# A change to a kernel

A Trainium2 kernel in raw Bass. Each change is traced through the code before it is run; then its result is given, and at the end why.

## The inputs

From the reference program:

~~~python
kernel_name = 'mk_seq_preln_d1_jaxref_r4_46033b'
_drawn_inputs = setup_inputs
def setup_inputs(seed: int=0):
    np.random.seed(seed)
    _w = jnp.asarray
    def _L0_attn_setup():
        import jax, jax.numpy as jnp
        import numpy as np
        D = 512
        H = 16
        HD = D // H
        key = jax.random.key(seed)
        k1, k2, k3 = jax.random.split(key, 3)
        x = jax.random.normal(k1, (2, 512, D), dtype=jnp.float32)
        Wqkv = jax.random.normal(k2, (D, 3 * D), dtype=jnp.float32) * D ** (-0.5)
        Wo = jax.random.normal(k3, (D, D), dtype=jnp.float32) * D ** (-0.5)
        return {'x': x, 'Wqkv': Wqkv, 'Wo': Wo}
    _L0_attn_in = _L0_attn_setup()
    def _L0_ffn_setup():
        import jax, jax.numpy as jnp
        import numpy as np
        D_MODEL = 512
        HIDDEN = int(2 * D_MODEL * 4 / 3)
        def ternary_quant(w):
            s = jnp.mean(jnp.abs(w))
            q = jnp.clip(jnp.round(w / s), -1.0, 1.0) * s
            return w + jax.lax.stop_gradient(q - w)
        key = jax.random.key(seed)
        k0, k1, k2, k3 = jax.random.split(key, 4)
        x = jax.random.normal(k0, (4, 1024, D_MODEL), dtype=jnp.float32)
        std_in = 1.0 / np.sqrt(D_MODEL)
        std_h = 1.0 / np.sqrt(HIDDEN)
        w1 = jax.random.uniform(k1, (HIDDEN, D_MODEL), jnp.float32, -std_in, std_in)
        w3 = jax.random.uniform(k2, (HIDDEN, D_MODEL), jnp.float32, -std_in, std_in)
        w2 = jax.random.uniform(k3, (D_MODEL, HIDDEN), jnp.float32, -std_h, std_h)
        return {'x': x, 'w1': w1, 'w3': w3, 'w2': w2}
    _L0_ffn_in = _L0_ffn_setup()
    _d = {'L0_attn_x': _L0_attn_in['x'], 'L0_attn_Wqkv': _L0_attn_in['Wqkv'], 'L0_attn_Wo': _L0_attn_in['Wo'], 'L0_ffn_w1': _L0_ffn_in['w1'], 'L0_ffn_w3': _L0_ffn_in['w3'], 'L0_ffn_w2': _L0_ffn_in['w2']}
    _x0 = _d['L0_attn_x']
    _d['L0_attn_x'] = jax.random.normal(jax.random.fold_in(jax.random.key(seed), 1), (4, 512, 512), dtype=_x0.dtype)
    del _x0
    return _d
def setup_inputs(seed=0):
    import zlib
    import numpy as np
    out = dict(_drawn_inputs(seed))
    spreads = {}
    factors = {}
    for name, (base, spread) in spreads.items():
        noise = np.random.default_rng([zlib.crc32(name.encode()), seed]).standard_normal(out[name].shape)
        drawn = base * np.exp(spread * noise) if base else spread * noise
        out[name] = jnp.asarray(drawn.astype(out[name].dtype))
    for name, factor in factors.items():
        out[name] = (out[name] * factor).astype(out[name].dtype)
    return out
~~~

## The kernel

This version passes the check below. Parts that the changes do not touch are left out, as marked.

~~~python
from contextlib import ExitStack
import concourse.bass as bass
from concourse import mybir
F32 = mybir.dt.float32
F16 = mybir.dt.float16
ACT = mybir.ActivationFunctionType
ALU = mybir.AluOpType
AX_X = mybir.AxisListType.X
AX_XY = mybir.AxisListType.XY
P = 128
D = 512
S = 512
BATCHES = 4
HD = 32
HEADS = D // HD
HG = P // HD
GROUPS = HEADS // HG
SLOTS = BATCHES * GROUPS
KC = D // P
ST = S // P
HIDDEN = int(2 * D * 4 / 3)
HC = -(-HIDDEN // P)
HLAST = HIDDEN - (HC - 1) * P
EPS = 1e-5
NORM_SCALE = 16.0
WEIGHT_TOP = 64.0
QK_SHRINK = 1.0 / 128
V_SHRINK = 1.0 / 16
MAX_UNIT = 32768.0
MASK = -1e30
LOWEST = -3e38
ROUND = 1.5 * 2.0 ** 23
G_SHRINK = 1.0 / 4096
NW = 4
WARM = 4
STACKS = 3
STACK_ROWS = {"q": ("hi", "lo", "hi"), "k": ("hi", "hi", "lo")}
UNITS = []
# ... lines 39 to 43 left out
NU = len(UNITS)
PIECES = NU // 2
BEFORE = [sum(len(unit) for unit in UNITS[:u]) for u in range(NU + 1)]
NP = BEFORE[NU]
SELECTS = 6
ADDS = 6
ADDING = 0
WEIGHTS = ("w1", "w3", "w2")
PARTS = 4
PIECE = {"w1": HC, "w3": HC, "w2": ST}
TURNED = HC * P
TURNS = {"w1": (range(0, 4), range(4, 8), range(8, HC)), "w3": (range(0, 4), range(4, 8), range(8, HC)),
         "w2": tuple(range(c, c + 1) for c in range(ST))}
def part(m, j):
    if m == "w2":
        return j, j + 1, HIDDEN
    return 3 * j, min(HC, 3 * j + 3), D
def chunks_under(m, j):
    _, end, cols = part(m, j)
    return -(-end * cols // D)
ORDERS = {
# ... lines 65 to 122 left out
        lin:3,0 gate:3,1 lin:3,1 gate:3,2 lin:3,2 gate:3,3 lin:3,3 gate:3,4 lin:3,4 gate:3,5 lin:3,5 gate:3,6
        lin:3,6 gate:3,7 lin:3,7 gate:3,8 lin:3,8 gate:3,9 lin:3,9 gate:3,10 lin:3,10
    """,
    "dve": """
        pad:w1 stats_x:0,0-3 top_part:0-1 xt:0,0 top_part:2-3 xt:0,1 top_turn:qk xt:0,2-3 split:0 top_v
        split:1-3 q:0 top_turn:v k:0 weight_mean:w1 split:8 stats_x:1,0 wo_max q:1 scores:0,0 k:1 split:4
        scores:0,1 split:5-7 scores:0,2 stats_x:1,1 xt:1,0 top_turn:wo scores:0,3 k:2 q:2 scores:0,4 pad:w3
        wo_split max_row:0 scores:1,0 xt:1,1 scores:1,1 q:3 scores:1,2-4 stats_x:1,2 max_row:1 scores:2,0-1 k:3
        weight_mean:w3 stats_x:1,3 scores:2,2 xt:1,2 scores:2,3 xt:1,3 scores:2,4 normalise:0,0 max_row:2
        scores:3,0 normalise:0,1 q:4 scores:3,1 stats_x:2,0 scores:3,2 k:4 stats_x:2,1 scores:3,3-4
        normalise:1,0-1 k:5 max_row:3 scores:4,0 q:5 xt:2,0 scores:4,1-2 xt:2,1 q:6 normalise:2,0 scores:4,3
        normalise:2,1 scores:4,4 q:7 max_row:4 scores:5,0 k:6 weight_mean:w2 scores:5,1-2 normalise:3,0
        stats_x:2,2 normalise:3,1 stats_x:2,3 scores:5,3 xt:2,2 scores:5,4 k:7 max_row:5 scores:6,0 xt:2,3
        scores:6,1 project:0,0 stats_y:0,0 scores:6,2 norm_y:0,0 project:0,1 stats_y:0,1 scores:6,3 norm_y:0,1
        yt:0,0 stats_x:3,0 yt:0,1 project:0,2-3 stats_y:0,2 scores:6,4 norm_y:0,2 stats_y:0,3 normalise:4,0
        yt:0,2 norm_y:0,3 normalise:4,1 yt:0,3 max_row:6 q:8 scores:7,0 k:8 scores:7,1-2 q:9 gate:0,0 lin:0,0
        scores:7,3 gate:0,1 scores:7,4 max_row:7 lin:0,1 gate:0,2 lin:0,2 scores:8,0 normalise:5,0-1 gate:0,3
        lin:0,3 scores:8,1 gate:0,4 q:10 scores:8,2 lin:0,4 stats_x:3,1 gate:0,5 lin:0,5 k:9 gate:0,6 scores:8,3
        normalise:6,0-1 lin:0,6 scores:8,4 gate:0,7 max_row:8 scores:9,0 lin:0,7 scores:9,1-2 gate:0,8 k:10
        lin:0,8 scores:9,3 gate:0,9 lin:0,9 gate:0,10 lin:0,10 scores:9,4 normalise:7,0-1 q:11 max_row:9 k:11
        down:0,0 xt:3,0 scores:10,0-1 down:0,1 xt:3,1 project:1,0 stats_x:3,2 stats_y:1,0 norm_y:1,0 scores:10,2
        yt:1,0 project:1,1 down:0,2 stats_x:3,3 stats_y:1,1 down:0,3 xt:3,2-3 scores:10,3 norm_y:1,1 project:1,2
        yt:1,1 stats_y:1,2 project:1,3 stats_y:1,3 norm_y:1,2 normalise:8,0 norm_y:1,3 yt:1,2 normalise:8,1
        yt:1,3 q:12 scores:10,4 max_row:10 k:12 scores:11,0 q:13 gate:1,0 lin:1,0 scores:11,1 gate:1,1 lin:1,1
        scores:11,2 normalise:9,0 gate:1,2 normalise:9,1 q:14 lin:1,2 k:13 scores:11,3 gate:1,3 lin:1,3
        scores:11,4 max_row:11 gate:1,4 lin:1,4 scores:12,0 gate:1,5 lin:1,5 scores:12,1 k:14 gate:1,6 lin:1,6
        scores:12,2-3 normalise:10,0-1 scores:12,4 gate:1,7 lin:1,7 gate:1,8 k:15 max_row:12 lin:1,8 gate:1,9
        scores:13,0 lin:1,9 q:15 scores:13,1 gate:1,10 lin:1,10 scores:13,2-3 normalise:11,0 down:1,0
        scores:13,4 normalise:11,1 max_row:13 scores:14,0 down:1,1-2 project:2,0 scores:14,1 stats_y:2,0
        scores:14,2-3 project:2,1 stats_y:2,1 norm_y:2,0 down:1,3 yt:2,0 scores:14,4 norm_y:2,1 project:2,2
        stats_y:2,2 project:2,3 norm_y:2,2 yt:2,1 max_row:14 yt:2,2 stats_y:2,3 norm_y:2,3 scores:15,0-1 yt:2,3
        normalise:12,0-1 gate:2,0 lin:2,0 scores:15,2 gate:2,1 lin:2,1 gate:2,2 lin:2,2 gate:2,3 scores:15,3
        normalise:13,0 lin:2,3 normalise:13,1 gate:2,4 scores:15,4 lin:2,4 gate:2,5 max_row:15 lin:2,5 gate:2,6
        lin:2,6 normalise:14,0-1 gate:2,7 lin:2,7 gate:2,8 lin:2,8 gate:2,9 lin:2,9 gate:2,10 lin:2,10
        normalise:15,0-1 down:2,0-1 project:3,0 stats_y:3,0 norm_y:3,0 project:3,1 stats_y:3,1 yt:3,0
        project:3,2 norm_y:3,1 stats_y:3,2 yt:3,1 project:3,3 norm_y:3,2 stats_y:3,3 yt:3,2 norm_y:3,3 yt:3,3
        down:2,2-3 gate:3,0 lin:3,0 gate:3,1 lin:3,1 gate:3,2 lin:3,2 gate:3,3 lin:3,3 gate:3,4 lin:3,4 gate:3,5
        lin:3,5 gate:3,6 lin:3,6 gate:3,7 lin:3,7 gate:3,8 lin:3,8 gate:3,9 lin:3,9 gate:3,10 lin:3,10
        down:3,0-3
    """,
    "pe": """
        xt:0,0 warm:0 xt:0,1-3 top_turn:qk warm:1-2 q:0 top_turn:v k:0 weight_mean:w1 q:1 k:1 v:0,0 scores:0,0
        v:0,1 scores:0,1 top_turn:wo q:2 scores:0,2 k:2 scores:0,3 v:0,2 scores:0,4 q:3 max_row:0 v:0,3
        scores:1,0 k:3 probs:0,0 scores:1,1 probs:0,1 scores:1,2 probs:0,2 scores:1,3 probs:0,3 scores:1,4
        probs:0,4 max_row:1 scores:2,0-1 warm:3 weight_mean:w3 scores:2,2 values:0 scores:2,3 sums:0 probs:1,0
        scores:2,4 probs:1,1-2 max_row:2 scores:3,0 probs:1,3 q:4 probs:1,4 scores:3,1 k:4 scores:3,2 values:1
        sums:1 probs:2,0 scores:3,3 probs:2,1 scores:3,4 probs:2,2 k:5 probs:2,3 q:5 probs:2,4 max_row:3
        scores:4,0 q:6 scores:4,1 values:2 scores:4,2 sums:2 probs:3,0 scores:4,3 probs:3,1-2 q:7 probs:3,3
        scores:4,4 probs:3,4 k:6 weight_mean:w2 max_row:4 scores:5,0 values:3 scores:5,1 sums:3 scores:5,2
        probs:4,0 k:7 probs:4,1 v:1,0 scores:5,3 probs:4,2 v:1,1 scores:5,4 v:1,2 max_row:5 scores:6,0 v:1,3
        scores:6,1 project:0,0 probs:4,3 scores:6,2 project:0,1 scores:6,3 probs:4,4 project:0,2 scores:6,4
        project:0,3 values:4 sums:4 probs:5,0 q:8 probs:5,1 k:8 probs:5,2 max_row:6 scores:7,0 q:9 scores:7,1
        probs:5,3 gate:0,0 probs:5,4 scores:7,2 lin:0,0 scores:7,3 gate:0,1 lin:0,1 scores:7,4 gate:0,2
        max_row:7 lin:0,2 values:5 scores:8,0 sums:5 probs:6,0 gate:0,3 probs:6,1 lin:0,3 scores:8,1 probs:6,2
        gate:0,4 q:10 lin:0,4 probs:6,3 scores:8,2 gate:0,5 probs:6,4 lin:0,5 gate:0,6 k:9 values:6 scores:8,3
        sums:6 lin:0,6 probs:7,0 gate:0,7 scores:8,4 probs:7,1 lin:0,7 probs:7,2 max_row:8 scores:9,0 gate:0,8
        probs:7,3 k:10 scores:9,1 probs:7,4 lin:0,8 scores:9,2 gate:0,9 scores:9,3 lin:0,9 gate:0,10 lin:0,10
        values:7 scores:9,4 sums:7 q:11 v:2,0 probs:8,0 max_row:9 v:2,1 k:11 probs:8,1 v:2,2 down:0,0
        scores:10,0 v:2,3 down:0,1 scores:10,1 project:1,0 scores:10,2 probs:8,2 down:0,2 probs:8,3 project:1,1
        down:0,3 scores:10,3 probs:8,4 project:1,2-3 values:8 scores:10,4 sums:8 probs:9,0 q:12 probs:9,1 k:12
        probs:9,2 q:13 probs:9,3 max_row:10 scores:11,0 gate:1,0 lin:1,0 probs:9,4 scores:11,1 gate:1,1 lin:1,1
        gate:1,2 values:9 scores:11,2 sums:9 probs:10,0 k:13 scores:11,3 q:14 lin:1,2 probs:10,1 gate:1,3
        probs:10,2 lin:1,3 probs:10,3 scores:11,4 gate:1,4 probs:10,4 max_row:11 lin:1,4 scores:12,0 gate:1,5
        lin:1,5 gate:1,6 k:14 scores:12,1 lin:1,6 scores:12,2 values:10 scores:12,3 sums:10 probs:11,0 gate:1,7
        scores:12,4 probs:11,1 lin:1,7 probs:11,2 gate:1,8 k:15 max_row:12 probs:11,3 lin:1,8 scores:13,0
        gate:1,9 q:15 probs:11,4 lin:1,9 gate:1,10 scores:13,1 lin:1,10 values:11 scores:13,2 sums:11 probs:12,0
        scores:13,3 down:1,0 probs:12,1 scores:13,4 down:1,1 max_row:13 probs:12,2 scores:14,0 down:1,2
        probs:12,3 project:2,0 scores:14,1 v:3,0 probs:12,4 scores:14,2 project:2,1 scores:14,3 down:1,3
        scores:14,4 project:2,2 max_row:14 scores:15,0 project:2,3 v:3,1-3 scores:15,1 values:12 scores:15,2
        sums:12 probs:13,0 gate:2,0 probs:13,1 lin:2,0 probs:13,2 gate:2,1 probs:13,3 lin:2,1 probs:13,4
        gate:2,2 lin:2,2 gate:2,3 values:13 scores:15,3 sums:13 probs:14,0 lin:2,3 probs:14,1 gate:2,4
        scores:15,4 probs:14,2 lin:2,4 probs:14,3 gate:2,5 probs:14,4 max_row:15 lin:2,5 gate:2,6 lin:2,6
        values:14 sums:14 probs:15,0 gate:2,7 probs:15,1 lin:2,7 probs:15,2 gate:2,8 lin:2,8 probs:15,3 gate:2,9
        probs:15,4 lin:2,9 gate:2,10 values:15 lin:2,10 sums:15 down:2,0-1 project:3,0-3 down:2,2-3 gate:3,0
        lin:3,0 gate:3,1 lin:3,1 gate:3,2 lin:3,2 gate:3,3 lin:3,3 gate:3,4 lin:3,4 gate:3,5 lin:3,5 gate:3,6
        lin:3,6 gate:3,7 lin:3,7 gate:3,8 lin:3,8 gate:3,9 lin:3,9 gate:3,10 lin:3,10 down:3,0-3
    """,
}
def steps_of(text):
    out = []
    for token in text.split():
        kind, _, names = token.partition(":")
        first, _, last = names.partition("-")
        names = [int(n) if n.isdigit() else n for n in first.split(",") if n]
        for n in range(int(last) - names[-1] + 1 if last else 1):
            out.append((kind, *names[:-1], names[-1] + n) if last else (kind, *names))
    return out
ORDER = {engine: steps_of(text) for engine, text in ORDERS.items()}
def numbered(engine, *kinds):
    return {step: n for n, step in enumerate(s for s in ORDER[engine] if s[0] in kinds)}
WORK = numbered("pe", "top_turn", "weight_mean", "xt", "q", "k", "v", "max_row", "project", "gate", "lin", "down", "sums", "values")
HALF = numbered("act", "xt", "yt", "q", "k", "max_row")
SPLIT = numbered("act", "split", "wo_split")
BORROWED = {step: next(s for s in ORDER["pe"][n:] if s in WORK)
            for n, step in enumerate(ORDER["pe"]) if step[0] == "warm"}
def bank_of(step):
    return WORK[step] % NW
def turn_of(step):
    return WORK[step] // NW + 1
TOPS = ("qk", "v", "wo")
def split_columns(j):
    if j == 2 * GROUPS:
        return slice(2 * D, 3 * D)
    g, k = divmod(j, 2)
    return slice(k * D + g * P, k * D + (g + 1) * P)
def build(nc, x, wqkv, wo, w1, w3, w2, out):
# ... lines 229 to 233 left out
    with ExitStack() as ctx:
        def sb(name, shape, dt):
            return ctx.enter_context(nc.sbuf_tensor(name, shape, dt))
        def psum(name, shape, dt):
            return ctx.enter_context(nc.psum_tensor(name, shape, dt))
        def sem(name):
            return ctx.enter_context(nc.semaphore(name))
# ... lines 241 to 263 left out
        spill = {key: nc.dram_tensor("_".join(key) + "_spill", [SLOTS, P, S], F16, kind="Internal").ap() for key in half}
# ... lines 265 to 268 left out
        early = sb("early", [P, NU * 512 + HG * (S - P)], F32)
        probs = early[:, 0:NU * 512].rearrange("p (u n) -> p u n", u=NU)
# ... lines 271 to 280 left out
        RAW = HC * D
# ... lines 282 to 296 left out
        def residual(b, i):
            return probs[:, i, :] if b == BATCHES - 1 else x_res[:, i, :]
        def x_rows(b, i):
            return wide["x"][i % 2] if b else first_rows[i]
        def tiles_turned(n, b, i):
            return 16 * (2 * (b - (n == "x")) + i // 2 + 1)
        def all_turned(engine, n, b):
            for i in (ST - 2, ST - 1):
                engine.wait_ge(rows_turned[n][i % 2], tiles_turned(n, b, i))
        def chunk_views(m, c):
            if m == "w2":
                return raw_down[:, c, :], nat[:, c * TURNED:c * TURNED + HIDDEN]
            if m == "w1":
                return raw[m][:, c * D:(c + 1) * D], nat_first[:, c * D:(c + 1) * D]
            return raw[m][:, c * D:(c + 1) * D], nat[:, c * D:(c + 1) * D]
        def raw_part(m, j):
            a, z, cols = part(m, j)
            return raw[m][:, a * cols:z * cols]
        def scalar(i, n=1):
            return scalars[:, i:i + n]
# ... lines 317 to 347 left out
        prob_full = sem("prob_full")
        prob_free = sem("prob_free")
        selected = sem("selected")
        added_done = sem("added_done")
# ... lines 352 to 378 left out
        ternary_done = sem("ternary_done")
        def full(engine, step):
            engine.wait_ge(work_full[bank_of(step)], turn_of(step))
        def emptied(engine, step):
            engine.wait_ge(work_free[bank_of(step)], turn_of(step))
        block = ctx.enter_context(nc.Block())
        @block.sync
        def _(sp):
            def weight_rows(m, j):
                a, z, _ = part(m, j)
                if j == PARTS - 1:
                    sp.wait_ge(pad_zeroed, 1 + (m != "w1"))
                whole = min(z, HC - 1)
                sp.dma_start(raw_rows[m][:, a:whole, :],
                             w_dram[m][a * P:whole * P, :].rearrange("(c p) n -> p c n", p=P)).then_inc(raw_loaded[j], 16)
                if z == HC:
                    sp.dma_start(raw_rows[m][0:HLAST, HC - 1, :], w_dram[m][(HC - 1) * P:HIDDEN, :]).then_inc(raw_loaded[j], 16)
# ... lines 396 to 403 left out
            def x_load(b, i):
                if b == 1:
                    for j in (i, i + 1):
                        if i < 2:
                            full(sp, ("xt", 0, j))
                if b > 1 or i > 1:
                    before = (b, i - 2) if i > 1 else (b - 1, i + 2)
                    sp.wait_ge(rows_turned["x"][i % 2], tiles_turned("x", *before))
                sp.dma_start(x_rows(b, i), x_v[b, :, i, :]).then_inc(x_loaded[i], 16)
            def turn_rows(step):
                kind, b, i = step
                n = kind[0]
                if kind == "xt":
                    if b > 1:
                        last = b - 2 if b == 2 else b - 1
                        for used in [(m, GROUPS * last + GROUPS - 1) for m in "qk"] + [("v", last, j) for j in range(ST)]:
                            full(sp, used)
                    sp.wait_ge(rows_split[n], ST * (b - 1) + i + 1)
                else:
                    if b:
                        full(sp, ("gate", b - 1, HC - 1))
                        full(sp, ("lin", b - 1, HC - 1))
                    else:
                        sp.wait_ge(turned["w2"], 16 * len(TURNS["w2"]))
# ... lines 428 to 430 left out
            def spill_halves(step):
                n, s = step
                emptied(sp, step)
                for part_ in ("hi", "lo"):
                    sp.dma_start(spill[n, part_][s], half[n, part_][:]).then_inc(spilled[n, part_], 16)
            def stack(s):
                if s >= STACKS:
                    sp.wait_ge(prob_full, NU * (s - STACKS + 1))
                else:
                    sp.wait_ge(unit_rows_set, s + 1)
                for n, stacks in (("q", q_stack), ("k", k_stack)):
                    for part_ in ("hi", "lo"):
                        sp.wait_ge(spilled[n, part_], 16 * (s + 1))
                        for j in [j for j, at in enumerate(STACK_ROWS[n]) if at == part_]:
                            sp.dma_start(stacks[s % STACKS][j * HD:(j + 1) * HD, :, :],
                                         spill[n, part_][s].rearrange("(h d) s -> d h s", h=HG)).then_inc(stacked[n][s % STACKS], 16)
            def max_row(step):
                s = step[1]
                emptied(sp, step)
                for j, src in enumerate((max_hi, max_lo)):
                    dst = q_stack[s % STACKS][3 * HD + j:3 * HD + j + 1, :, :].rearrange("o h (t q) -> o (h t) q", q=P)
                    sp.dma_start(dst, src[:]).then_inc(max_placed[s % STACKS], 16)
            def down(step):
                _, b, i = step
                emptied(sp, step)
                sp.dma_start(out_v[b, :, i, :], residual(b, i)).then_inc(out_stored[i], 16)
            def res_load(b, i):
                if b == BATCHES - 1:
                    full(sp, ("sums", SLOTS - 1))
                elif b:
                    sp.wait_ge(out_stored[i], 16 * b)
                else:
                    for used in [(m, 2 * GROUPS - 1) for m in "qk"] + [("v", 1, j) for j in range(ST)]:
                        full(sp, used)
                sp.dma_start(residual(b, i), x_v[b, :, i, :]).then_inc(res_loaded[i], 16)
            def weight_load(m, j):
                if m == "w3":
                    if j == 0:
                        sp.wait_ge(weights_split, 2 * GROUPS + 1)
                    weight_rows(m, j)
                    return
                a, z, _ = part(m, j)
                sp.wait_ge(ternary_done, HC * WEIGHTS.index(m) - HC + chunks_under(m, j))
                sp.dma_start(raw_down[:, a:z, :],
                             w2.rearrange("(c p) n -> p c n", p=P)[:, a:z, :]).then_inc(raw_loaded[j], 16)
            def weight_turn(m, c):
                a, z = TURNS[m][c][0], TURNS[m][c][-1] + 1
                sp.wait_ge(ternary_done, HC * WEIGHTS.index(m) + z)
                if m == "w2":
                    sp.dma_start_transpose(t_down[:, :, a * P:z * P],
                                           nat[:, a * TURNED:z * TURNED]).then_inc(turned[m], 16)
                else:
                    sp.dma_start_transpose(t_up[m][:, a:z, :, :].rearrange("p c k r -> p (c k) r"),
                                           (nat_first if m == "w1" else nat)[:, a * D:z * D]).then_inc(turned[m], 16)
# ... lines 485 to 506 left out
        def _(pool):
# ... lines 508 to 513 left out
            def power(n, b, i):
                pool.wait_ge(var_done[n], ST * b + i + 1)
                pool.tensor_tensor(rstd[n][:, i:i + 1], var_eps[n][:, i:i + 1], neg_half[:, 0:1],
                                   ALU.pow).then_inc(rstd_done[n], 1)
                if n == "x":
                    pool.wait_ge(rstd_done[n], ST * b + i + 1)
                    pool.tensor_scalar(shift[:, i:i + 1], mean_var[n][:, i, 0:1], rstd[n][:, i:i + 1], -1.0,
                                       ALU.mult, ALU.mult).then_inc(shift_done, 1)
            def constants():
                pool.memset(mask[:], 0.0).then_inc(zeroed, 1)
                pool.wait_ge(zeroed, 3)
                pool.affine_select(out=mask[:, S - P:S], in_=mask[:, S - P:S], compare_op=ALU.is_ge, fill=MASK, base=0,
                                   pattern=[[-1, P]], channel_multiplier=1).then_inc(mask_made, 1)
            def unit_rows(i):
                pool.memset(k_stack[i][:], MAX_UNIT).then_inc(unit_rows_set, 1)
            def select(s, pair):
                u = 5 * pair
                pool.wait_ge(prob_free, NU * s + u + 5)
                blocks = probs[:, u:u + 5, :].rearrange("p u (k c) -> p (u k) c", c=P)
                for first, step_, n in ((0, 4, 5), (7, 3, 2), (19, 1, 1)):
                    view = blocks[:, first:first + step_ * (n - 1) + 1:step_, :]
                    pool.affine_select(out=view, in_=view, compare_op=ALU.is_ge, fill=0.0, base=0,
                                       pattern=[[0, n], [1, P]], channel_multiplier=-1).then_inc(selected, 1)
            def add(s, pair):
                u = 5 * pair
                pool.wait_ge(selected, SELECTS * s + 3 * (pair + 1))
                sums = added[:, 2 * pair:2 * pair + 2, :]
                n = ADDS * (s - ADDING) + 3 * pair
                pool.tensor_tensor(sums, probs[:, u:u + 4:3, P:S], probs[:, u + 1:u + 5:3, 0:S - P],
                                   ALU.add).then_inc(added_done, 1)
                pool.wait_ge(added_done, n + 1)
                pool.tensor_tensor(sums[:, :, P:3 * P], sums[:, :, P:3 * P],
                                   probs[:, u + 2, :].rearrange("p (h c) -> p h c", h=2), ALU.add).then_inc(added_done, 1)
                pool.wait_ge(added_done, n + 2)
                pool.tensor_tensor(sums[:, :, 2 * P:3 * P], sums[:, :, 2 * P:3 * P],
                                   probs[:, u + 1:u + 5:3, S - P:S], ALU.add).then_inc(added_done, 1)
            def ot(s):
                pool.wait_ge(o_hi_done, s + 1)
                pool.tensor_tensor(ot_lo[:, s % GROUPS, :], o_sb[:], ot_hi[:, s % GROUPS, :],
                                   ALU.subtract).then_inc(o_lo_done, 1)
            def lin(b, c):
                m = P if c < HC - 1 else HLAST
                pool.wait_ge(g_hi_done, HC * b + c + 1)
                pool.tensor_tensor(g_lo[0:m, c, :], g32[c % 2][0:m, :], g_hi[0:m, c, :],
                                   ALU.subtract).then_inc(g_lo_done, 1)
            def weight_round(m, c):
                if c == 0:
                    pool.wait_ge(inv_made, WEIGHTS.index(m) + 1)
                rows = HLAST if m != "w2" and c == HC - 1 else P
                src = chunk_views(m, c)[0][0:rows]
                pool.tensor_scalar(src, src, scalars[0:rows, inv_s[m]:inv_s[m] + 1], ROUND, ALU.mult,
                                   ALU.add).then_inc(rounded, 1)
            for step in ORDER["pool"]:
# ... lines 567 to 574 left out
                elif step[0] == "probs":
                    if step[2] in (2, 4):
                        select(step[1], step[2] // 2 - 1)
                    if step[1] >= ADDING and step[2] in (3, 4):
                        add(step[1], step[2] - 3)
                elif step[0] == "ot":
# ... lines 581 to 586 left out
        def _(act):
            def split(step):
                cols = split_columns(step[1])
                act.wait_ge(w_scaled, 1 + (step[1] == 2 * GROUPS))
                act.activation(wqkv_hi[:, :, cols], wqkv_raw[:, :, cols], ACT.Copy,
                               scale=scalar(w_scale + (step[1] == 2 * GROUPS))).then_inc(weights_hi, 1)
            def wo_split():
                act.wait_ge(w_scaled, 3)
                act.activation(wo_hi[:], wo_raw, ACT.Copy, scale=scalar(w_scale + 2)).then_inc(weights_hi, 1)
            def norm_x(b, i):
                act.wait_ge(shift_done, ST * b + i + 1)
                act.activation(x_rows(b, i), x_rows(b, i), ACT.Identity, bias=shift[:, i:i + 1],
                               scale=rstd["x"][:, i:i + 1]).then_inc(norm_done["x"], 1)
            def turned_high(step):
                i = step[2]
                full(act, step)
                act.activation(xt[:, 0:KC, i * P:(i + 1) * P],
                               work[bank_of(step)][:].rearrange("p (c s) -> p c s", c=KC),
                               ACT.Copy).then_inc(half_done, 1)
            def rows_high(step):
                kind, b, i = step
                n = kind[0]
                act.wait_ge(norm_done[n], ST * b + i + 1)
                act.activation(split_rows[n][i % 2][:, 0:D], wide[n][i % 2], ACT.Copy).then_inc(half_done, 1)
            def qk_high(step):
                n, s = step
                if s:
                    for part_ in ("hi", "lo"):
                        act.wait_ge(spilled[n, part_], 16 * s)
                full(act, step)
                act.activation(half[n, "hi"][:], work[bank_of(step)][:], ACT.Copy, scale=QK_SHRINK).then_inc(half_done, 1)
            def v(step):
                full(act, step)
                act.activation(v_sb[:, step[2], :], work[bank_of(step)][:], ACT.Copy,
                               scale=V_SHRINK).then_inc(work_free[bank_of(step)], 1)
            def max_row(step):
                s = step[1]
                if s:
                    act.wait_ge(max_placed[(s - 1) % STACKS], 32 * ((s - 1) // STACKS + 1))
                full(act, step)
                act.activation(max_hi[:], work[bank_of(step)][0:HG * ST, 0:P], ACT.Copy,
                               scale=-1.0 / MAX_UNIT).then_inc(half_done, 1)
            def exp(s, p):
                if s == 0 and p == 0:
                    act.wait_ge(turned["w1"], 16 * len(TURNS["w1"]))
                for u in (2 * p, 2 * p + 1):
                    act.wait_ge(prob_full, NU * s + u + 1)
                    act.activation(probs[:, u, :], prob_bank[u % 2][:], ACT.Exp,
                                   scale=scalar(exp_scale)).then_inc(prob_free, 1)
            def ot(s):
                emptied(act, ("values", s))
                act.activation(ot_hi[:, s % GROUPS, :], o_sb[:], ACT.Copy).then_inc(o_hi_done, 1)
            def gate(step):
                _, b, c = step
                m = P if c < HC - 1 else HLAST
                full(act, step)
                if c:
                    emptied(act, ("lin", b, c - 1))
                act.activation(sig[0:m, :], work[bank_of(step)][0:m, :], ACT.Tanh,
                               scale=scalars[0:m, tanh_scale:tanh_scale + 1]).then_inc(tanh_done, 1)
            def lin(step):
                c = step[2]
                m = P if c < HC - 1 else HLAST
                emptied(act, step)
                act.activation(g_hi[0:m, c, :], g32[c % 2][0:m, :], ACT.Copy).then_inc(g_hi_done, 1)
            def weight_sum(m, j):
                n = WEIGHTS.index(m)
                loads = 2 * (n + 1) - (m == "w2") if j == PARTS - 1 else n + 1
                act.wait_ge(raw_loaded[j], 16 * loads)
                src = raw_part(m, j)
                if PARTS * n + j:
                    act.wait_ge(abs_summed, PARTS * n + j)
                act.activation(magnitudes[:, 0:src.shape[1]], src, ACT.Abs,
                               accum_out=scalar(abs_part[m] + j)).then_inc(abs_summed, 1)
            def weight_ternary(m, c):
                act.wait_ge(rounded, HC * WEIGHTS.index(m) + c + 1)
                if c == 0:
                    if m == "w1":
                        act.wait_ge(neg_round_set, 1)
                    elif m == "w3":
                        act.wait_ge(weights_split, len(SPLIT))
                    else:
                        act.wait_ge(turned["w3"], 16 * len(TURNS["w3"]))
                if m == "w1" and c:
                    act.wait_ge(ternary_done, c // 2 + 1)
                src, dst = chunk_views(m, c)
                act.activation(dst, src, ACT.Sign, bias=scalar(neg_round)).then_inc(ternary_done, 1)
            for step in ORDER["act"]:
                if step[0] == "norm_x":
                    norm_x(step[1], step[2])
                elif step[0] == "xt" and step[1] == 0:
                    turned_high(step)
                elif step[0] in ("xt", "yt"):
# ... lines 680 to 703 left out
        def _(dve):
            steps_done = [0]
            def scalar_step(ins):
                steps_done[0] += 1
                ins.then_inc(setup, 1)
                dve.wait_ge(setup, steps_done[0])
            def statistics(n, b, src, i):
                dve.bn_stats(stats[n][:, i, :], src).then_inc(stats_done[n], 1)
                dve.wait_ge(stats_done[n], ST * b + i + 1)
                dve.bn_aggr(mean_var[n][:, i, :], stats[n][:, i, :]).then_inc(aggr_done[n], 1)
                dve.wait_ge(aggr_done[n], ST * b + i + 1)
                dve.tensor_scalar(var_eps[n][:, i:i + 1], mean_var[n][:, i, 1:2], EPS, NORM_SCALE ** -2,
                                  ALU.add, ALU.mult).then_inc(var_done[n], 1)
            dve.memset(scalar(neg_round), -ROUND).then_inc(neg_round_set, 1)
            def norm_y(b, i):
                if b or i > 1:
                    before = (b, i - 2) if i > 1 else (b - 1, i + 2)
                    dve.wait_ge(rows_turned["y"][i % 2], tiles_turned("y", *before))
                dve.wait_ge(rstd_done["y"], ST * b + i + 1)
                dve.tensor_scalar(wide["y"][i % 2], residual(b, i), mean_var["y"][:, i, 0:1], rstd["y"][:, i:i + 1],
                                  ALU.subtract, ALU.mult).then_inc(norm_done["y"], 1)
            def top_part(c):
                dve.wait_ge(qk_loaded[c], 16)
                dve.tensor_reduce(scalar(top_parts + c), wqkv_raw[:, c, 0:2 * D], AX_X, ALU.max,
                                  apply_absolute_value=True).then_inc(part_max_done, 1)
                if c == KC - 1:
                    dve.wait_ge(part_max_done, KC)
                    dve.tensor_reduce(scalar(top_rows), scalar(top_parts, KC), AX_X, ALU.max).then_inc(rows_found, 1)
                    on_diagonal(0)
            def on_diagonal(n):
                if n == 0:
                    dve.wait_ge(ident_made, 1)
                dve.wait_ge(rows_found, n + 1)
                dve.tensor_scalar(diagonal[n], ident[:], scalar(top_rows + n), None, ALU.mult).then_inc(diagonal_made, 1)
            def top_v():
                dve.wait_ge(v_loaded, 16)
                dve.tensor_reduce(scalar(top_rows + 1), wqkv_raw[:, :, 2 * D:3 * D], AX_XY, ALU.max,
                                  apply_absolute_value=True).then_inc(rows_found, 1)
                on_diagonal(1)
            def wo_max():
                dve.wait_ge(wo_loaded, 16)
                dve.tensor_reduce(scalar(top_rows + 2), wo_raw.rearrange("p c n -> p (c n)"), AX_X, ALU.max,
                                  apply_absolute_value=True).then_inc(rows_found, 1)
                on_diagonal(2)
            def top_turn(step):
                bank, n = bank_of(step), TOPS.index(step[1])
                full(dve, step)
                dve.tensor_reduce(scalar(top + n), work[bank][:, 0:P], AX_X, ALU.max).then_inc(work_free[bank], 1)
                emptied(dve, step)
# ... lines 753 to 763 left out
            def split(step):
                cols = split_columns(step[1])
                dve.wait_ge(weights_hi, SPLIT[step] + 1)
                dve.scalar_tensor_tensor(wqkv_lo[:, :, cols], wqkv_raw[:, :, cols], scalar(w_scale + (step[1] == 2 * GROUPS)),
                                         wqkv_hi[:, :, cols], ALU.mult, ALU.subtract).then_inc(weights_split, 1)
            def wo_split(step):
                dve.wait_ge(weights_hi, SPLIT[step] + 1)
                dve.scalar_tensor_tensor(wo_lo[:], wo_raw, scalar(w_scale + 2), wo_hi[:],
                                         ALU.mult, ALU.subtract).then_inc(weights_split, 1)
            def turned_low(step):
                i, bank = step[2], bank_of(step)
                cols = slice(i * P, (i + 1) * P)
                dve.wait_ge(half_done, HALF[step] + 1)
                dve.tensor_tensor(xt[:, KC:2 * KC, cols], work[bank][:].rearrange("p (c s) -> p c s", c=KC), xt[:, 0:KC, cols],
                                  ALU.subtract).then_inc(work_free[bank], 1)
            def rows_low(step):
                n, i = step[0][0], step[2]
                both = split_rows[n][i % 2]
                dve.wait_ge(half_done, HALF[step] + 1)
                dve.scalar_tensor_tensor(both[:, D:2 * D], wide[n][i % 2], 1.0, both[:, 0:D],
                                         ALU.mult, ALU.subtract).then_inc(rows_split[n], 1)
            def qk_low(step):
                n, bank = step[0], bank_of(step)
                dve.wait_ge(half_done, HALF[step] + 1)
                dve.scalar_tensor_tensor(half[n, "lo"][:], work[bank][:], QK_SHRINK, half[n, "hi"][:],
                                         ALU.mult, ALU.subtract).then_inc(work_free[bank], 1)
            def max_row(step):
                bank = bank_of(step)
                dve.wait_ge(half_done, HALF[step] + 1)
                dve.scalar_tensor_tensor(max_lo[:], work[bank][0:HG * ST, 0:P], -1.0 / MAX_UNIT, max_hi[:],
                                         ALU.mult, ALU.subtract).then_inc(work_free[bank], 1)
            def maxima(s, p):
                if s == 0 and p == 0:
                    dve.wait_ge(mask_made, 1)
                for u in (2 * p, 2 * p + 1):
                    dve.wait_ge(score_full, NU * s + u + 1)
                    for j, (h, tile, off, n) in enumerate(UNITS[u]):
                        k = NP * s + BEFORE[u] + j
                        if k > 1:
                            dve.wait_ge(score_free, k - 1)
                        dve.tensor_tensor_reduce(masked[:, k % 2, 0:n], score_bank[u % 2][:, off:off + n],
                                                 mask[:, S - n:S], 1.0, LOWEST, ALU.add, ALU.max,
                                                 row_max[:, h, tile:tile + 1]).then_inc(score_free, 1)
            def normalise(s, part_):
                cols = slice(part_ * S // 2, (part_ + 1) * S // 2)
                sums, values = ("sums", s), ("values", s)
                if part_ == 0:
                    full(dve, sums)
                    full(dve, values)
                    if s:
                        dve.wait_ge(o_lo_done, s)
                    dve.reciprocal(o_sb[:, cols], work[bank_of(sums)][:, cols]).then_inc(inverted, 1)
                    dve.wait_ge(inverted, s + 1)
                    dve.tensor_tensor(o_sb[:, cols], work[bank_of(values)][:, cols], o_sb[:, cols], ALU.mult)
                else:
                    dve.reciprocal(o_sb[:, cols], work[bank_of(sums)][:, cols]).then_inc(work_free[bank_of(sums)], 1)
                    emptied(dve, sums)
                    dve.tensor_tensor(o_sb[:, cols], work[bank_of(values)][:, cols], o_sb[:, cols],
                                      ALU.mult).then_inc(work_free[bank_of(values)], 1)
            def project(step):
                _, b, i = step
                bank = bank_of(step)
                full(dve, step)
                dve.wait_ge(res_loaded[i], 16 * (b + 1))
                dve.scalar_tensor_tensor(residual(b, i), work[bank][:], scalar(project_scale), residual(b, i),
                                         ALU.mult, ALU.add).then_inc(work_free[bank], 1)
            def gate(step):
                _, b, c = step
                bank = bank_of(step)
                m = P if c < HC - 1 else HLAST
                dve.wait_ge(tanh_done, HC * b + c + 1)
                dve.scalar_tensor_tensor(sig[0:m, :], sig[0:m, :], 1.0, work[bank][0:m, :],
                                         ALU.add, ALU.mult).then_inc(work_free[bank], 1)
            def lin(step):
                _, b, c = step
                bank = bank_of(step)
                m = P if c < HC - 1 else HLAST
                full(dve, step)
                emptied(dve, ("gate", b, c))
                if HC * b + c >= 2:
                    dve.wait_ge(g_lo_done, HC * b + c - 1)
                dve.scalar_tensor_tensor(g32[c % 2][0:m, :], sig[0:m, :], G_SHRINK, work[bank][0:m, :],
                                         ALU.mult, ALU.mult).then_inc(work_free[bank], 1)
            def down(step):
                _, b, i = step
                bank = bank_of(step)
                full(dve, step)
                dve.scalar_tensor_tensor(residual(b, i), work[bank][:], scalar(down_scale), residual(b, i),
                                         ALU.mult, ALU.add).then_inc(work_free[bank], 1)
            def pad(m):
                if m != "w1":
                    dve.wait_ge(weights_split, 2 * GROUPS + 1)
                dve.memset(raw_rows[m][:, HC - 1, :], 0.0).then_inc(pad_zeroed, 1)
            def weight_mean(step):
                m, bank = step[1], bank_of(step)
                full(dve, step)
                dve.tensor_reduce(scalar(abs_all[m]), work[bank][:, 0:PARTS], AX_X, ALU.add).then_inc(work_free[bank], 1)
                emptied(dve, step)
# ... lines 862 to 871 left out
            for step in ORDER["dve"]:
# ... lines 873 to 877 left out
                elif step[0] == "top_part":
                    top_part(step[1])
                elif step[0] == "xt" and step[1] == 0:
                    turned_low(step)
                elif step[0] == "top_v":
# ... lines 883 to 899 left out
                elif step[0] == "normalise":
                    normalise(step[1], step[2])
                elif step[0] == "project":
                    project(step)
                elif step[0] == "stats_y":
                    emptied(dve, ("project", step[1], step[2]))
                    statistics("y", step[1], residual(step[1], step[2]), step[2])
                elif step[0] == "gate":
# ... lines 908 to 912 left out
                elif step[0] == "pad":
                    pad(step[1])
                elif step[0] == "weight_mean":
                    weight_mean(step)
        @block.tensor
        def _(pe):
            pe.wait_ge(ident_made, 1)
            def open_work(step):
                bank = bank_of(step)
                if turn_of(step) > 1:
                    pe.wait_ge(work_free[bank], turn_of(step) - 1)
                return bank
            def products(bank, terms):
                for n, (lhs, rhs) in enumerate(terms):
                    last = pe.matmul(bank, lhs, rhs, start=(n == 0), stop=(n == len(terms) - 1))
                return last
            def warm(step):
                bank = open_work(BORROWED[step])
                for _ in range(WARM):
                    pe.matmul(work[bank][:, 0:P], ident[:], ident[:], start=True, stop=True)
            def split_terms(a_hi, a_lo, b_hi, b_lo):
                return [(a_hi, b_hi), (a_hi, b_lo), (a_lo, b_hi)]
            def turn(step, src, ready, n):
                bank = open_work(step)
                pe.wait_ge(ready, n)
                for c in range(KC):
                    last = pe.transpose(work[bank][:, c * P:(c + 1) * P], src[:, c * P:(c + 1) * P], ident[:])
                last.then_inc(work_full[bank], 1)
            def top_turn(step):
                bank = open_work(step)
                pe.wait_ge(consts_done, 1)
                pe.wait_ge(diagonal_made, TOPS.index(step[1]) + 1)
                pe.matmul(work[bank][:, 0:P], ones[:], diagonal[TOPS.index(step[1])],
                          start=True, stop=True).then_inc(work_full[bank], 1)
            def weight_mean(step):
                bank, m = bank_of(step), step[1]
                open_work(step)
                pe.wait_ge(abs_summed, PARTS * (WEIGHTS.index(m) + 1))
                pe.matmul(work[bank][:, 0:PARTS], ones[:], scalar(abs_part[m], PARTS),
                          start=True, stop=True).then_inc(work_full[bank], 1)
            def qk(step):
                n, s = step
                b, g = divmod(s, GROUPS)
                bank = open_work(step)
                if g == 0 and n == "q":
                    if b:
                        all_turned(pe, "x", b)
# ... lines 960 to 970 left out
            def v(step):
                _, b, i = step
                bank = open_work(step)
                if b == 0 and i == 0:
                    pe.wait_ge(weights_split, SPLIT["split", 2 * GROUPS] + 1)
                rows = slice(i * P, (i + 1) * P)
                terms = []
                for c in range(KC):
                    terms += [(a[:, c, rows], w[:, c, 2 * D:3 * D])
                              for a, w in split_terms(x_turned[b][:, 0:KC], x_turned[b][:, KC:2 * KC], wqkv_hi, wqkv_lo)]
                products(work[bank][:], terms).then_inc(work_full[bank], 1)
            def scores(s, p):
                if p == 0:
                    for n in "qk":
                        pe.wait_ge(stacked[n][s % STACKS], 16 * 3 * (s // STACKS + 1))
                q, k = q_stack[s % STACKS], k_stack[s % STACKS]
                for u in (2 * p, 2 * p + 1):
                    if NU * s + u >= 2:
                        pe.wait_ge(score_free, NP * s + BEFORE[u - 1] if u else NP * (s - 1) + BEFORE[NU - 1])
                    for h, tile, off, n in UNITS[u]:
                        last = pe.matmul(score_bank[u % 2][:, off:off + n], q[0:3 * HD, h, tile * P:(tile + 1) * P],
                                         k[0:3 * HD, h, 0:n], start=True, stop=True)
                    last.then_inc(score_full, 1)
            def max_row(step):
                bank = open_work(step)
                pe.wait_ge(score_free, NP * (step[1] + 1))
                pe.transpose(work[bank][0:HG * ST, 0:P], row_max[:].rearrange("p h t -> p (h t)"),
                             ident[:]).then_inc(work_full[bank], 1)
# ... lines 999 to 1013 left out
            def place(h, kt):
                return [(u, off, n) for u in range(NU) for hh, tile, off, n in UNITS[u]
                        if (hh, tile) == (h, ST - 1 - kt)][0]
            def values(step):
                s = step[1]
                b, g = divmod(s, GROUPS)
# ... lines 1020 to 1031 left out
                last.then_inc(work_full[bank], 1)
            def sums(step):
                s = step[1]
                bank = open_work(step)
# ... lines 1036 to 1051 left out
                last.then_inc(work_full[bank], 1)
            def project(step):
                _, b, i = step
                bank = open_work(step)
                if i == 0:
                    pe.wait_ge(o_lo_done, GROUPS * (b + 1))
                    if b == 0:
                        pe.wait_ge(weights_split, len(SPLIT))
                rows = slice(i * P, (i + 1) * P)
                terms = []
                for c in range(GROUPS):
                    terms += [(a[:, c, rows], w[:, c, :]) for a, w in split_terms(ot_hi, ot_lo, wo_hi, wo_lo)]
                products(work[bank][:], terms).then_inc(work_full[bank], 1)
            def up(step):
                kind, b, c = step
                rows = P if c < HC - 1 else HLAST
                bank = open_work(step)
                if c == 0 and kind == "gate":
                    all_turned(pe, "y", b)
                w = t_up["w1" if kind == "gate" else "w3"]
                if c == 0 and b == 0:
                    m = "w1" if kind == "gate" else "w3"
                    pe.wait_ge(turned[m], 16 * len(TURNS[m]))
                terms = [(w[:, c, k, 0:rows], y[:, k, :]) for k in range(KC) for y in (yt_hi, yt_lo)]
                products(work[bank][0:rows, :], terms).then_inc(work_full[bank], 1)
            def down(step):
                _, b, i = step
                bank = open_work(step)
                if b == 0 and i == 0:
                    pe.wait_ge(turned["w2"], 16 * len(TURNS["w2"]))
                for c in range(HC):
# ... lines 1083 to 1085 left out
                    for g in (g_hi, g_lo):
                        last = pe.matmul(work[bank][:], g[0:m, c, i * P:(i + 1) * P], t_down[0:m, c, :],
                                         start=(c == 0 and g is g_hi), stop=(c == HC - 1 and g is g_lo))
                last.then_inc(work_full[bank], 1)
            for step in ORDER["pe"]:
                if step[0] == "warm":
                    warm(step)
                elif step[0] == "xt":
                    turn(step, first_rows[step[2]], norm_done["x"], step[2] + 1)
                elif step[0] == "top_turn":
                    top_turn(step)
                elif step[0] == "weight_mean":
                    weight_mean(step)
                elif step[0] in ("q", "k"):
                    qk(step)
# ... lines 1101 to 1106 left out
                elif step[0] == "probs":
                    probs_(step[1], step[2])
                elif step[0] == "values":
                    values(step)
                elif step[0] == "sums":
                    sums(step)
                elif step[0] == "project":
                    project(step)
                elif step[0] in ("gate", "lin"):
                    up(step)
                elif step[0] == "down":
                    down(step)
_INS = ["L0_attn_x", "L0_attn_Wqkv", "L0_attn_Wo", "L0_ffn_w1", "L0_ffn_w3", "L0_ffn_w2"]
def kernel(**inputs):
# ... lines 1121 to 1125 left out
    for name in _INS:
        a = np.ascontiguousarray(inputs[name])
        arrays[f"in_{name}"] = a
        args.append(nc.dram_tensor(f"in_{name}", a.shape, mybir.dt.from_np(a.dtype), kind="ExternalInput").ap())
    out = nc.dram_tensor("out_y", (BATCHES, S, D), F32, kind="ExternalOutput").ap()
# ... lines 1131 to 1134 left out
~~~

## The check

Each version is built for the chip and then run in the instruction-level simulator with its race detector on. The run must end, and the outputs must be finite and agree with the reference within bounds. A version can fail by a data race, a semaphore race, a deadlock, NaN or inf, wrong values, a read of memory that it has not written, or a refusal by the build. The simulator fills memory that was never written with NaN and refuses most reads of bytes that still belong to an earlier tile.

## Change 1, to the kernel above

~~~diff
--- before.py
+++ after.py
@@ -164,16 +164,16 @@
         xt:0,0 warm:0 xt:0,1-3 top_turn:qk warm:1-2 q:0 top_turn:v k:0 weight_mean:w1 q:1 k:1 v:0,0 scores:0,0
         v:0,1 scores:0,1 top_turn:wo q:2 scores:0,2 k:2 scores:0,3 v:0,2 scores:0,4 q:3 max_row:0 v:0,3
         scores:1,0 k:3 probs:0,0 scores:1,1 probs:0,1 scores:1,2 probs:0,2 scores:1,3 probs:0,3 scores:1,4
-        probs:0,4 max_row:1 scores:2,0-1 warm:3 weight_mean:w3 scores:2,2 values:0 scores:2,3 sums:0 probs:1,0
+        probs:0,4 max_row:1 scores:2,0-1 warm:3 weight_mean:w3 scores:2,2 values:0 scores:2,3 probs:1,0 sums:0
         scores:2,4 probs:1,1-2 max_row:2 scores:3,0 probs:1,3 q:4 probs:1,4 scores:3,1 k:4 scores:3,2 values:1
-        sums:1 probs:2,0 scores:3,3 probs:2,1 scores:3,4 probs:2,2 k:5 probs:2,3 q:5 probs:2,4 max_row:3
-        scores:4,0 q:6 scores:4,1 values:2 scores:4,2 sums:2 probs:3,0 scores:4,3 probs:3,1-2 q:7 probs:3,3
+        probs:2,0 sums:1 scores:3,3 probs:2,1 scores:3,4 probs:2,2 k:5 probs:2,3 q:5 probs:2,4 max_row:3
+        scores:4,0 q:6 scores:4,1 values:2 scores:4,2 probs:3,0 sums:2 scores:4,3 probs:3,1-2 q:7 probs:3,3
         scores:4,4 probs:3,4 k:6 weight_mean:w2 max_row:4 scores:5,0 values:3 scores:5,1 sums:3 scores:5,2
         probs:4,0 k:7 probs:4,1 v:1,0 scores:5,3 probs:4,2 v:1,1 scores:5,4 v:1,2 max_row:5 scores:6,0 v:1,3
         scores:6,1 project:0,0 probs:4,3 scores:6,2 project:0,1 scores:6,3 probs:4,4 project:0,2 scores:6,4
-        project:0,3 values:4 sums:4 probs:5,0 q:8 probs:5,1 k:8 probs:5,2 max_row:6 scores:7,0 q:9 scores:7,1
+        project:0,3 values:4 probs:5,0 sums:4 q:8 probs:5,1 k:8 probs:5,2 max_row:6 scores:7,0 q:9 scores:7,1
         probs:5,3 gate:0,0 probs:5,4 scores:7,2 lin:0,0 scores:7,3 gate:0,1 lin:0,1 scores:7,4 gate:0,2
-        max_row:7 lin:0,2 values:5 scores:8,0 sums:5 probs:6,0 gate:0,3 probs:6,1 lin:0,3 scores:8,1 probs:6,2
+        max_row:7 lin:0,2 values:5 scores:8,0 probs:6,0 sums:5 gate:0,3 probs:6,1 lin:0,3 scores:8,1 probs:6,2
         gate:0,4 q:10 lin:0,4 probs:6,3 scores:8,2 gate:0,5 probs:6,4 lin:0,5 gate:0,6 k:9 values:6 scores:8,3
         sums:6 lin:0,6 probs:7,0 gate:0,7 scores:8,4 probs:7,1 lin:0,7 probs:7,2 max_row:8 scores:9,0 gate:0,8
         probs:7,3 k:10 scores:9,1 probs:7,4 lin:0,8 scores:9,2 gate:0,9 scores:9,3 lin:0,9 gate:0,10 lin:0,10
~~~

### Trace

1. The diff has one hunk, in the text `ORDERS["pe"]`. Five adjacent groups change: `sums:0 probs:1,0`, `sums:1 probs:2,0`, `sums:2 probs:3,0`, `sums:4 probs:5,0` and `sums:5 probs:6,0` become probs first, sums second. Touched by these steps, among others: `prob_bank[0..1]`, `prob_full`, `prob_free`, `probs[:, 0, :]`, `added`, one work bank per sums. Slots 3 and 6 onward keep sums first. No shape or allocation changes.

2. Does the work bank numbering move? `WORK = numbered("pe", "top_turn", ..., "sums", "values")` excludes "probs" and "warm". Swapping a probs step with a sums step leaves every number, so `bank_of`, `turn_of` and the `work_free` counts stand. `BORROWED` looks only at the next WORK step after each warm; warm:0 to warm:3 all precede the first swap and still find the same steps. This closes.

3. Could the swap make a cycle? The body of `probs_` (lines 999 to 1013) is left out. From the printed side, `exp` gives `prob_free` after reading each bank, and waits only for `prob_full, NU * s + u + 1` (plus `turned["w1"]` at s = 0, p = 0). `sums` is next on the queue, and its inputs come from pool and ACT work for slot s already under way. No printed wait for slot s + 1 piece 0 needs sums of slot s. No cycle appears.

4. What do the units hold? `select` views `blocks` of 128 columns and masks block 0, 4, 8, 12, 16, then 7, 10, then 19. So per pair of heads: unit u is 512 wide (key tile 0, queries 0..511), u+1 is 384 + 128, u+2 is 256 + 256, u+3 is 512, u+4 is 384 + 128. That gives NU = 10, PIECES = 5, NP = 16, 2 units per piece.

5. What must `sums` read? `add` forms `probs[:, u:u + 4:3, P:S] + probs[:, u + 1:u + 5:3, 0:S - P]`, then adds unit u+2 and the last 128 columns of u+1 and u+4. `added` has HG * (S - P) = 4 * 384 columns: queries 128..511 only. Queries 0..127 have a contribution only from key tile 0, in columns 0..127 of units 0, 3, 5 and 8, and `added` holds none of it. `normalise` takes the reciprocal of all 512 columns of the sums bank. So although lines 1036 to 1051 are left out, the first 128 columns of head 0 can come only from `probs[:, 0, 0:P]`, read by the PE in `sums`.

6. Who overwrites that unit next? `exp(1, 0)` does `act.activation(probs[:, u, :], prob_bank[u % 2][:], ACT.Exp, ...)` for u = 0 and 1, after `act.wait_ge(prob_full, 11)` and 12. In the version before, the matmuls raising `prob_full` to 11 were issued after `sums:0`; the Trainium skill's TensorE page states that matmuls complete in program order, so that wait also covered the reads of sums:0. After the change, 11 and 12 are reached by products issued before `sums:0`. The wait covers values:0 only.

7. Does another ACT wait restore the order? ACT's order list is left out. `ot(0)` there would wait for values emptied, hence `normalise:0,1`. On the DVE that step follows `scores:3,0`, whose PE step comes after probs:1,1 and 1,2. Those pieces reuse the two prob banks, so they need `exp(1, 0)` finished. Had `ot(0)` stood before `exp(1, 0)` on ACT, the passing version would hang; so it stands later and gives no order. Nothing else printed in `exp` follows sums:0.

8. A second pair: `add(0, 0)` on pool reads units 0 and 1, ending with `added_done`. Any wait for that in sums:0 formerly preceded prob_full 11; it now follows. Whether `values` also waits on it is left out. As for `added` itself, `add(1, 0)` needs `prob_free` up to 15 through `select`, hence probs:1,2, issued after sums:0; that part is still ordered.

9. The other four pairs (slots 1, 2, 4, 5) have the same shape: `exp(s + 1, 0)` against `sums(s)` on units 0 and 1. `stack` waits `prob_full` at full slots only, unaffected.

10. Weighing: no hang or build refusal is in view. The certain fault is an ACT write of `probs[:, 0, :]` that no semaphore orders against the PE read in `sums`, first met at slot 0. Overwritten exponentials could also spoil values, but the detector should meet the unordered pair first. The forecast is a data race.

Verdict before the run: it fails with a data race (chance of passing: 4 in 100).

### Result

The version failed with a data race.

~~~text
RaceCondition: Single-core race (core 0)
WRITE(early) without proper synchronization with prior op READ(early) which is PE instruction #264, but this WRITE is only synchronized with PE instructions through #261.
Prior Instruction I-4263 :  PE Matmult wait:S[added_done]>=6 out=[dt.float32@work0_set:[[512, 32], [1, 128]]] in=[dt.float32@early_set:[[6656, 128], [1, 128]], dt.float32@ones_set:[[128, 128], [1, 32]]] start_tensor_calc=True stop_tensor_calc=True tile_size=(128, 32) tile_position=(0, 0) 
Current Instruction I-1424 : ACT Activation wait:S[prob_full]>=11 out=[dt.float32@early_set:[[6656, 128], [1, 512]]] in=[dt.float32@prob_bank0_set:[[512, 128], [1, 512]], 0, dt.float32@scalars_set+9:[[64, 128], [1, 1]], 0] func=ActivationFunctionType.Exp  update:S[prob_free]++1
~~~

## Trying a fix

Step 6 found this. PE Matmult #264, waiting `added_done` >= 6, is the read in `sums`; ACT's `Exp`, after `prob_full` >= 11, is `exp(1, 0)`, ordered only through PE #261. `exp` must wait for the previous slot's `sums`; that wait covers all five swaps.

~~~diff
--- before.py
+++ after.py
@@ -630,4 +630,6 @@
                 if s == 0 and p == 0:
                     act.wait_ge(turned["w1"], 16 * len(TURNS["w1"]))
+                if s and p == 0:
+                    full(act, ("sums", s - 1))
                 for u in (2 * p, 2 * p + 1):
                     act.wait_ge(prob_full, NU * s + u + 1)
~~~

The wait follows the last matmul of `sums`, which itself waited for `added_done`, so PE's reads and likely pool's additions precede the overwrite. Before the change `exp(s + 1, 0)` already came after `sums(s)`, so the edge itself is old. A cycle would need `probs:1,0` to depend on `sums:0` through left-out code; none is printed. `work_full` rises only in PE order, so its counts stay safe. A hidden second fault is the main doubt. Chance of passing: 91 in 100.

The patched version passed the check.

The run confirms that the added wait orders the pair and that its counts bring no deadlock; the patched version was not run on a chip. It cures the fault with all five swaps kept. It gives up the overlap of `exp(s + 1, 0)` with `sums(s)`; at slots that the change left alone, `prob_full` already gave that order. That the pool's additions precede the overwrite rests partly on left-out lines of `sums`.

## Why change 1 failed

A counter raised on a matmul covers PE work issued up to its increment and nothing behind it; this follows from step 6 and from the message. Before the change the queue order of `sums` ahead of the next slot's first products protected the exponentials, though no wait in `exp` named `sums`.

A chip could be harmed: the Trainium skill's architecture overview says that the engines run in parallel and synchronize only through semaphores, and `sums:0` may stall on its additions while ACT overwrites the exponentials it still needs.

The trace in hindsight. Step 6 decided it, with step 5 inferring the read of `probs[:, 0, 0:P]` from `added`; the message bears out the 128 columns. Step 9 is loose: "against `sums(s)` on units 0 and 1". By step 5 the PE needs only unit 0 of the two; unit 1 enters through the pool's `add`.

The result settles what step 8 left open about `sums`: a matmul there waits for all six additions of slot 0. Steps 3 and 7 leaned on the unprinted `probs_` and ACT order; the race shows that no other wait ordered the pair, as step 7 argued.

No message reported step 8's second pair, the pool's reads against `exp(1, 0)`. The patched version orders it at slot 0, since ACT now waits for `sums`, which waits for the additions.

To carry over. When two steps on one in-order engine queue are swapped, list every semaphore the moved-ahead step raises, and check whether a waiter on another engine relied on that count to cover the reads or writes of the step now issued later, or the work that this step waited for.
